# A change to a kernel

A Trainium2 kernel in raw Bass. Each change is traced through the code before it is run; then its result is given, and at the end why.

## The inputs

From the reference program:

~~~python
kernel_name = 'mk_gnn_preln_d4_gnn_r8_d1b5dc'
~~~

The reference program's inputs, by name, type and shape:

~~~text
x: float32 [384, 1024]
src: int32 [6144]
dst: int32 [6144]
edge_type_5: int32 [6144]
edge_type_8: int32 [6144]
edge_weight: float32 [6144]
L0_gnn_edge_type_weights: float32 [4]
L0_gnn_wq: float32 [1024, 1024]
L0_gnn_bq: float32 [1024]
L0_gnn_wk: float32 [1024, 1024]
L0_gnn_bk: float32 [1024]
L0_gnn_wv: float32 [1024, 1024]
L0_gnn_bv: float32 [1024]
L0_gnn_wiq: float32 [1024, 1024]
L0_gnn_biq: float32 [1024]
L0_gnn_wik: float32 [1024, 1024]
L0_gnn_bik: float32 [1024]
L0_gnn_wiv: float32 [1024, 1024]
L0_gnn_biv: float32 [1024]
L0_gnn_wo: float32 [1024, 1024]
L0_gnn_bo: float32 [1024]
L1_gnn_weight: float32 [8, 1024, 1024]
L1_gnn_root: float32 [1024, 1024]
L1_gnn_bias: float32 [1024]
L1_gnn_w_gate: float32 [2048, 1024]
L1_gnn_b_gate: float32 [1024]
L2_gnn_W_self0: float32 [1024, 1024]
L2_gnn_W_neigh0: float32 [1024, 1024]
L2_gnn_b0: float32 [1024]
L2_gnn_W_self1: float32 [1024, 1024]
L2_gnn_W_neigh1: float32 [1024, 1024]
L2_gnn_b1: float32 [1024]
L3_gnn_bias: float32 [1024]
~~~

## The kernel

This version passes the check below. Parts that the changes do not touch are left out, as marked.

~~~python
from contextlib import ExitStack
import concourse.bass as bass
from concourse import mybir
ALU = mybir.AluOpType
ACT = mybir.ActivationFunctionType
AX = mybir.AxisListType
F32 = mybir.dt.float32
F32R = mybir.dt.float32r
I32 = mybir.dt.int32
P = 128
RING = 4
EPS = 1e-5
MASKED = -1e30
def need(eng, sem, value):
    if not (isinstance(value, int) and value <= 0):
        eng.wait_ge(sem, value)
# ... lines 17 to 23 left out
def build(nc, x, src, dst, et5, et8, ew, etw, wq, bq, wk, bk, wv, bv, wiq, biq, wik, bik, wiv, biv,
          wo, bo, rel_w, root, bias1, w_gate, b_gate, w_self0, w_neigh0, b0, w_self1, w_neigh1, b1,
          bias3, out):
    N, D = x.shape
    E = src.shape[0]
# ... lines 29 to 31 left out
    NT = N // P
    KT = D // P
    EC = E // P
    HALF = D // 2
    SCALE = float(DH) ** -0.5
    CHUNKS = EC // R
    LATER = 8.0 * P
    GROUP = 2
    assert N == NT * P and D == KT * P and E == EC * P and DH == 64 and EC == R * CHUNKS
    PIECES = P // 32
    ctx = ExitStack()
    with ctx:
        def sb(name, shape, dt, scope=ctx):
            return scope.enter_context(nc.sbuf_tensor(name, shape, dt))
# ... lines 46 to 48 left out
        ident = sb("ident", [P, P], F32)
# ... lines 50 to 54 left out
        rel_r = sb("rel_r", [P, 2, NT, N], F32R)
        rows_b = sb("rows_b", [P, RING, CHUNKS * P], F32)
        e_col = sb("e_col", [P, 4, EC], F32)
        spare_i = sb("spare_i", [P, 2, EC], I32)
        etw_b = sb("etw_b", [P, 4], F32)
        sp = sb("sp", [P, 6, 4], F32)
        spare = sb("spare", [P, 2, EC], F32)
        order = sb("order", [P, (2 * GROUP - 1) * P], F32)
        same = sb("same", [P, 2, GROUP * P], F32)
        met = sb("met", [P, 2, EC], F32)
        moved = sb("moved", [P, 3, EC], F32)
        picked = sb("picked", [P, 3, CHUNKS], F32)
        edge_val = sb("edge_val", [P, EC], F32)
        type_val = sb("type_val", [P, EC], F32)
        weight_sum = sb("weight_sum", [P, EC], F32)
        cell = sb("cell", [P, 3, EC], I32)
# ... lines 71 to 80 left out
        raw = [sb(f"raw{i}", [P, D], F32) for i in range(RING)]
        whi_all = sb("whi_all", [P, RING, KT, P], F32R)
        wlo_all = sb("wlo_all", [P, RING, KT, P], F32R)
        whi = [whi_all[:, i, :, :] for i in range(RING)]
# ... lines 85 to 87 left out
        whi_row = [w[:, :, :].rearrange("p k n -> p (k n)") for w in whi]
        wlo_row = [w[:, :, :].rearrange("p k n -> p (k n)") for w in wlo]
        graph_base = nc.sbuf_base
        with ExitStack() as scope:
            sb("left_over", [P, (3 * 2 * KT * N - NT * D)], F32, scope)
            h0 = sb("h0", [P, NT, D], F32, scope)
            e_in = sb("e_in", [EC, 4, P], I32, scope)
            e_row = sb("e_row", [EC, 4, P], F32, scope)
        with ExitStack() as scope:
            acts = sb("acts", [P, 4, 2, KT, N], F32R, scope)
        with ExitStack() as scope:
            sb("places_0_2", [P, 3, 2, KT, N], F32R, scope)
            pt = [sb(f"pt_{s}", [P, 2, NT, N], F32R, scope) for s in ("hi", "lo")]
# ... lines 101 to 112 left out
        with ExitStack() as scope:
            sb("place_0", [P, 2, KT, N], F32R, scope)
            wo_t = [sb(f"wo_t_{s}", [P, RING, KT, P], F32R, scope) for s in ("hi", "lo")]
        with ExitStack() as scope:
            u = sb("u", [P, NT, D], F32, scope)
            h_row = [sb(f"h_row_{s}", [P, NT, D], F32R, scope) for s in ("hi", "lo")]
            mean_f = sb("mean_f", [P, 2, N], F32, scope)
            mean = [sb(f"mean_{s}", [P, 2, N], F32R, scope) for s in ("hi", "lo")]
            planes = sb("planes", [P, N], F32R, scope)
            inv = sb("inv", [P, N], F32, scope)
            w3 = [sb(f"w3_{s}", [P, NT, N], F32R, scope) for s in ("hi", "lo")]
            h = sb("h", [P, NT, D], F32, scope)
            h_t = [sb(f"h_t_{s}", [P, KT, N], F32R, scope) for s in ("hi", "lo")]
# ... lines 126 to 129 left out
        mask_d = nc.dram_tensor("mask_d", (N * N + GROUP * P, 1), F32, kind="Internal").ap()
        count_d = nc.dram_tensor("count_d", (R * N * N + GROUP * P, 1), F32, kind="Internal").ap()
        weight_d = nc.dram_tensor("weight_d", (N * N + GROUP * P, 1), F32, kind="Internal").ap()
        def plane(table, r):
            return table[r * N * N:(r + 1) * N * N, 0].rearrange("(t p n) -> p t n", p=P, n=N)
        ps = ctx.enter_context(nc.psum_tensor("ps", [P, 8, 512], F32))
        names = """x_in edges_in etw_in bcol_in brow_in out_stored
# ... lines 137 to 142 left out
            turned turn_hi turn_lo
            tile_turned weight_turned w_hi w_lo w_used out_hi out_lo
# ... lines 145 to 152 left out
        S = {n: sem(n) for n in names}
        raw_in = [sem(f"raw_in{i}") for i in range(RING)]
        rows_in = [sem(f"rows_in{i}") for i in range(RING)]
        mask_scattered = [sem(f"mask_scattered{q}") for q in range(GROUP)]
        counts_added = [sem(f"counts_added{q}") for q in range(GROUP)]
        weights_added = [sem(f"weights_added{q}") for q in range(GROUP)]
        rel_in = [sem(f"rel_in{i}") for i in range(2)]
        x_part = [sem(f"x_part{nt}") for nt in range(NT)]
        v_staged = [sem(f"v_staged_{s}") for s in ("even", "odd")]
        T_WO = 6 * KT
# ... lines 163 to 168 stand in the diff
        T_GX = T_REL + R * KT
        T_GU = T_GX + KT
        T_S0 = T_GU + KT
        T_N0 = T_S0 + KT
        T_S1 = T_N0 + KT
        T_N1 = T_S1 + KT
        T_END = T_N1 + KT
# ... lines 176 to 182 stand in the diff
        START = ((0, 0, KT), (1, 0, KT), (2, 0, KT // 2), (2, KT // 2, KT))
        def start_block(nt, k0, k1):
            return ps[:, 2 + 2 * nt + k0 // 4:2 + 2 * nt + k1 // 4, :].rearrange("p b (k n) -> p (b k) n", n=P)
        H_ALL = (4, 10, 16, 22, 25)
        KEY, REL_KEY, KEY_T, TYPE = range(4)
        def use_of_slot(g, j):
            return (g * (KT // RING) + (j // RING + 1)) * 16 + (PIECES - 1) * 16 * (T_WO // RING)
        def use_in_pieces(g, j):
            return (g * (KT // RING) + (j // RING + 1)) * 16 * PIECES
        def landed(eng, signals, c):
            for q in range(GROUP):
                need(eng, signals[q], 16 * ((c - q + GROUP - 1) // GROUP))
        def others(c):
            g = c // GROUP % (CHUNKS // GROUP)
            return slice(GROUP * P * g, GROUP * P * (g + 1)), slice(P * (GROUP - 1 - c % GROUP),
                                                                    P * (2 * GROUP - 1 - c % GROUP))
        def score_bank(pair, nt):
            return ((4, 2, 4), (2, 0, 2), (0, 2, 0))[min(pair, 2)][nt]
        def place_of_mean(q, k):
            return k % 3 if isinstance(q, int) and q >= R else k % 2
        def sums_of(q, k):
            i = place_of_mean(q, k)
            return mean_f[:, i, :] if i < 2 else sc_more[:, 0, 0, :]
# ... lines 206 to 211 stand in the diff
        @block.sync
        def _(sp_):
            x_rows = x.rearrange("(t p) d -> p t d", p=P)
            for nt in range(NT):
                sp_.dma_start(xres[:, nt, :], x_rows[:, nt, :]).then_inc(x_part[nt], 16)
            def key_rows(s):
                need(sp_, S["rows_free"], s - RING + 1)
                sp_.dma_start(rows_b[:, s % RING, :],
                              rows_d[s // R, s % R * CHUNKS * P:(s % R + 1) * CHUNKS * P].partition_broadcast(P))\
                   .then_inc(rows_in[s % RING], 16)
            def weight_rows(r):
                for f, row in enumerate((rows_d[0], ew)):
                    s = 2 * R + 2 * r + f
                    sp_.wait_ge(S["rows_free"], s - RING + 1)
                    sp_.dma_start(rows_b[:, s % RING, :], row[r * CHUNKS * P:(r + 1) * CHUNKS * P]
                                  .partition_broadcast(P)).then_inc(rows_in[s % RING], 16)
            def relation_counts(r):
# ... lines 229 to 231 left out
                sp_.dma_start(rel_r[:, r % 2, :, :].bitcast(F32), plane(count_d, r)).then_inc(rel_in[r % 2], 16)
            def load(t0, rows_of, n):
                def four(i4):
                    for s in range(RING):
                        t = t0 + i4 + s
                        if t0 >= T_ROOT + RING:
                            sp_.wait_ge(S["w_lo"], t - RING + 1)
# ... lines 239 to 242 left out
                        sp_.dma_start(raw[s][:, :], rows_of(i4 + s)).then_inc(raw_in[s], 16)
# ... lines 244 to 248 left out
            def rows(w):
                return lambda i: w[bass.ds(i * P, P), :]
            def load_in_pieces(g, of_tile, before):
                for j in range(KT):
                    before(g * KT + j)
                    need(sp_, S["tile_turned"], g * KT + j - RING + 1)
                    for b in range(PIECES):
                        sp_.dma_start(raw[j % RING][32 * b:32 * b + 32, :].rearrange("o (c f) -> o c f", c=4),
# ... lines 257 to 279 left out
            for g, w in enumerate((wq, wk, wv)):
                load_in_pieces(g, w.rearrange("(c j o) (b f) -> j b o c f", c=4, j=KT, b=PIECES), tables)
            def stage_v(o):
# ... lines 283 to 285 left out
                need(sp_, S["pv_done"], o - 1)
                sp_.dma_start(v_st[:, o % 2, :, :, d0:d0 + DH].bitcast(F32),
                              v_rows[:, :, :, DH * o:DH * o + DH].bitcast(F32)).then_inc(v_staged[o % 2], 16)
            for g, w in enumerate((wiq, wik, wiv)):
                load_in_pieces(g + 3, w.rearrange("(j c o) (b f) -> j b o c f", j=KT, c=4, b=PIECES), tables)
            landed(sp_, mask_scattered, EC)
            sp_.dma_start(mask[:, :, :], plane(mask_d, 0)).then_inc(S["mask_in"], 16)
            load(T_WO, rows(wo), 1)
# ... lines 294 to 297 left out
            load(T_ROOT, rows(root), 1)
            load(T_ROOT + RING, lambda i: root[bass.ds((i + RING) * P, P), :], 1)
            landed(sp_, counts_added, EC)
# ... lines 301 to 307 left out
            def load_relation(r):
                for k in range(KT):
# ... lines 310 to 313 left out
                    sp_.wait_ge(S["w_lo"], t - RING + 1)
                    sp_.dma_start(raw[k % RING][:, :], rel_w[r, P * k:P * k + P, :]).then_inc(raw_in[k % RING], 16)
# ... lines 316 to 318 left out
            load(T_GU, rows(w_gate), KT // RING)
            landed(sp_, weights_added, EC)
            sp_.dma_start(mask[:, :, :], plane(weight_d, 0)).then_inc(S["weight_in"], 16)
            for t0, w in ((T_S0, w_self0), (T_N0, w_neigh0), (T_S1, w_self1), (T_N1, w_neigh1)):
                load(t0, rows(w), KT // RING)
            out_rows = out.rearrange("(t p) d -> p t d", p=P)
            for signal, nt, cols in (("out_based", 0, slice(N, D)), ("out_based", 1, slice(N, D)),
                                     ("out_done", 0, slice(0, N)), ("out_based", 2, slice(N, D)),
                                     ("out_done", 1, slice(0, N)), ("out_done", 2, slice(0, N))):
                sp_.wait_ge(S[signal], nt + 1)
                sp_.dma_start(out_rows[:, nt, cols], u[:, nt, cols]).then_inc(S["out_stored"], 16)
            sp_.wait_ge(S["out_stored"], 16 * 2 * NT)
        @block.tensor
        def _(pe):
            def turn_edges():
                pe.wait_ge(S["edge_rows"], 1)
# ... lines 335 to 351 stand in the diff
                if j == 0:
                    pe.wait_ge(S["scores_read"], H * NT)
                if j in (2, 3):
                    pe.wait_ge(S["w_lo"], T_WO + j - 1)
                if j == 4:
                    pe.wait_ge(S["pt_lo"], H * NT)
                if j == 5:
                    pe.wait_ge(S["pair_made"], H // 2)
                    pe.wait_ge(S["spread_read"], H // 2)
# ... lines 361 to 368 stand in the diff
                i = 0
                for k in range(KT):
                    if ready:
                        ready(k)
                    for stationary, moving in ((whi, 0), (whi, 1), (wlo, 0)):
                        mm = pe.matmul(ps[:, j % 2, 0:N], stationary[j % RING][:, k, :],
                                       acts[:, a, moving, k, :], start=i == 0, stop=i == 3 * KT - 1)
                        i += 1
                mm.then_inc(S["w_used"], 1)
            pe.wait_ge(S["ident_made"], 2)
            for n, (nt, k0, k1) in enumerate(START):
# ... lines 380 to 382 left out
                for k in range(k0, k1):
                    mm = pe.transpose(ps[:, 2 + 2 * nt + k // 4, P * (k % 4):P * (k % 4) + P],
                                      h0[:, nt, P * k:P * k + P], ident[:, :])
# ... lines 386 to 388 left out
            pe.transpose(ps[:, 2, 0:6 * KT], b_in[:, :], ident[0:6 * KT, 0:6 * KT]).then_inc(S["bcol_made"], 1)
            pe.wait_ge(S["edge_cols"], 1)
            def turned_at(k):
                n = 1 + min(n for n, (nt, k0, k1) in enumerate(START) if nt == NT - 1 and k < k1)
                if k == 0 or n > 1 + min(n for n, (nt, k0, k1) in enumerate(START) if nt == NT - 1 and k - 1 < k1):
# ... lines 394 to 398 left out
            def value_unit(g, n):
                half, nt = divmod(n, NT)
                if nt == 0:
                    pe.wait_ge(S["w_lo"], g * KT + 2 * half + 2)
# ... lines 403 to 406 left out
                slots = slice(2 * half % RING, 2 * half % RING + 2)
# ... lines 408 to 414 left out
                else:
                    mm.then_inc(S["w_used"], 2)
            def scores(pair, nt):
# ... lines 418 to 427 left out
                for n, (a, c) in enumerate(((0, 0), (0, 1), (1, 0))):
                    for e in range(2):
                        d = slice(DH * e, DH * e + DH)
# ... lines 431 to 435 left out
            def turn_probs(o, m):
# ... lines 437 to 441 left out
                for nt in range(NT):
                    mm = pe.transpose(ps[:, 4 + (o * NT + m) % 2, P * nt:P * nt + P],
                                      sc[o % 4][:, nt, P * m:P * m + P], ident[:, :])
# ... lines 445 to 460 left out
            def spread_sums(pair):
# ... lines 462 to 466 left out
                for nt in range(NT):
                    mm = pe.transpose(ps[:, 7, P * nt:P * nt + P], rinv_cols[:, pair % 2, nt, :], ident[:, :])
# ... lines 469 to 512 left out
            def output_blocks(f, nt, blocks):
                for k in blocks:
                    if f == 0 and nt == 0 and k >= KT - 2:
                        pe.wait_ge(S["last_lo"], k - (KT - 3))
                    for a, w in ((0, 0), (0, 1), (1, 0)):
                        weight = (whi_all, wlo_all)[w] if f == 0 else wo_t[w]
# ... lines 519 to 523 left out
                elif k == KT - 1:
                    mm.then_inc(S["w_used"], RING)
            pe.wait_ge(S["pair_lo"], KT - 2)
            pe.wait_ge(S["w_lo"], T_WO + RING)
# ... lines 528 to 539 left out
            pe.wait_ge(S["w_lo"], T_WO + KT)
# ... lines 541 to 554 left out
            def row_block(t, slot, stationary, k, first=False, bank_free=None):
                pe.wait_ge(S["w_lo"], t + 1)
# ... lines 557 to 560 left out
                mm.then_inc(S["w_used"], 1)
            def last_two_blocks(t, one, two, two_ready):
                pe.wait_ge(S["w_lo"], t + 2)
# ... lines 564 to 566 left out
                for nt in range(NT):
                    if nt == NT - 1:
                        mm = row_tile(t, (KT - 2) % RING, *one, nt)
                        mm.then_inc(S["w_used"], 1)
                    mm = row_tile(t + 1, (KT - 1) % RING, *two, nt, last=True)
                    mm.then_inc(S["sum_ready" if nt < NT - 1 else "w_used"], 1)
            def node_by_node(t, blocks, between, halves=False):
                for nt in range(NT):
                    if halves and nt == NT - 1:
                        for f in range(2):
                            for t_k, stationary, k, ready in blocks:
                                for a, weight in ((0, whi_row), (0, wlo_row), (1, whi_row)):
                                    mm = pe.matmul(ps[:, 2 * nt + f, :], stationary[a][:, k, P * nt:P * nt + P],
                                                   weight[t_k % RING][:, HALF * f:HALF * f + HALF], start=False,
                                                   stop=t_k == t + len(blocks) - 1 and a == 1, skip_group_check=True)
                                if f:
                                    mm.then_inc(S["w_used"], 1)
# ... lines 584 to 587 left out
                    for n, (t_k, stationary, k, ready) in enumerate(blocks):
                        if nt == 0:
                            pe.wait_ge(S["w_lo"], t_k + 1)
                            ready()
                        mm = row_tile(t_k, t_k % RING, stationary, k, nt, last=n == len(blocks) - 1)
                        if nt == NT - 1:
                            mm.then_inc(S["w_used"], 1)
# ... lines 595 to 617 left out
            def counts_in(r, i):
                return lambda: pe.wait_ge(rel_in[i], 16 * (r // 2 + 1) if isinstance(r, int) else r * 8 + 16 - 8 * i)
            def own_product(t0, y0, source, q, edges, ready, ahead, bank_free=None):
# ... lines 621 to 623 left out
                def unit(nt):
                    pe.wait_ge(S["h_ready"], h0 + nt + 1)
                    turn_tile(y0 + nt, source, nt)
                for nt in range(NT):
                    if bank_free:
                        bank_free(nt)
                    pe.wait_ge(S["turn_lo"], y0 + nt + 1)
                    for k in range(FIRST):
                        pe.wait_ge(S["w_lo"], t0 + k + 1)
                        mm = row_tile(t0 + k, k % RING, h_t, k, nt, first=k == 0)
                        if nt == NT - 1:
                            mm.then_inc(S["w_used"], 1)
                        if (nt, k) in units:
                            unit(units[nt, k])
                        if nt == NT - 1 and k % 2 == 0:
                            pe.wait_ge(S["h_ready"], H_ALL[max(q - R + 1, 0) + 1])
                            turn(rest + FIRST + k // 2, source, FIRST + k // 2)
                for k in range(FIRST, KT):
                    if k == KT - 1:
                        pe.wait_ge(S["row_lo"], (q - R + 1) * NT + NT if q >= R else NT)
                        start_relation(q, edges, ready, lambda: pe.wait_ge(S["turn_lo"], rest + KT))
                    pe.wait_ge(S["turn_lo"], rest + k + 1)
                    row_block(t0 + k, k % RING, h_t, k)
                    if k + 2 < KT:
                        turn(rest + k + 2, source, k + 2)
# ... lines 649 to 674 left out
            slots = [rel_r[:, i, :, :] for i in range(2)]
            own_product(T_ROOT, Y_H1, h, 0, slots[0], counts_in(0, 0), 0,
# ... lines 677 to 684 left out
            for k in range(KT):
                row_block(T_GX + k, k % RING, h_t, k, first=k == 0,
                          bank_free=(lambda nt: pe.wait_ge(S["u_ready"], 2 * nt + 2)) if k == 0 else None)
                turn(Y_U + k, u, k)
            for k in range(FIRST):
                pe.wait_ge(S["turn_lo"], Y_U + k + 1)
# ... lines 691 to 699 left out
            def turned_u(k):
                return lambda: pe.wait_ge(S["turn_lo"], Y_U + k + 1)
# ... lines 702 to 715 left out
            for nt in range(NT):
                for a, w in ((0, 0), (0, 1), (1, 0)):
                    if w == 0:
                        pe.wait_ge(S["turn_lo" if a else "turn_hi"], Y_H3 + nt + 1)
                    for k in range(NT):
                        mm = pe.matmul(ps[:, nt, 0:N], h_t[a][:, k, P * nt:P * nt + P], w3[w][:, k, :],
# ... lines 722 to 727 left out
        def _(act):
            for f, field in enumerate((src, dst, et8, et5)):
                act.dma_start(e_in[:, f, :], field.rearrange("(c p) -> c p", p=P)).then_inc(S["edges_in"], 16)
            act.wait_ge(S["ones_made"], 1)
            act.activation(std[:, 0, :], epsc[:, :], ACT.Sqrt).then_inc(S["ones_made"], 1)
            act.dma_start(etw_b[:, :], etw.partition_broadcast(P)).then_inc(S["etw_in"], 16)
            def norm_std(n, nt):
                act.wait_ge(S["var_ready"], NT * n + nt + 1)
                act.activation(std[:, nt, :], mv[:, nt, 1:2], ACT.Sqrt, bias=epsc[:, 0:1]).then_inc(S["std_ready"], 1)
            def norm_relu(n, nt, target, parts):
                act.wait_ge(S["shift_ready"], NT * n + nt + 1)
                for part in parts:
                    act.activation(target[:, nt, part], xres[:, nt, part], ACT.Relu, bias=shift[:, nt, :],
# ... lines 741 to 751 stand in the diff
                act.activation(h0[:, nt, :].rearrange("p (f b i) -> p b f i", f=KT, b=4)[:, :, k0:k1],
                               xres[:, nt, :].rearrange("p (b f i) -> p b f i", f=KT, b=4)[:, :, k0:k1],
                               ACT.Relu, bias=shift[:, nt, :], scale=rstd[:, nt, :]).then_inc(S["h_ready"], 1)
            def start_high(n):
                nt, k0, k1 = START[n]
                act.wait_ge(S["start_turned"], n + 1)
                act.activation(acts[:, 0, 0, k0:k1, P * nt:P * nt + P], start_block(nt, k0, k1), ACT.Copy)\
                   .then_inc(S["start_hi"], 1)
            HALVES = [slice(0, HALF), slice(HALF, D)]
            def tile_high(g, j):
                act.wait_ge(S["tile_turned"], g * KT + (j + 1))
                act.wait_ge(S["w_used"], g * KT + (j + 1))
                act.activation(whi[j % RING][:, :, :].rearrange("p f (c o) -> p f c o", c=4), wt_tiles[j % 2],
                               ACT.Copy).then_inc(S["w_hi"], 1)
            def column_high(j):
                act.wait_ge(S["weight_turned"], j + 1)
# ... lines 768 to 775 stand in the diff
                act.wait_ge(S["w_used"], t + 1 if used is None else used)
                act.activation(whi_row[slot], raw[slot][:, :], ACT.Copy).then_inc(S["w_hi"], 1)
            def row_high_at(t, used=None):
                row_high(t, t % RING, use_of_slot(t // KT, t % KT), used)
            act.wait_ge(S["ones_made"], 3)
            norm_std(0, 0)
            norm_relu_0(*START[0])
            norm_std(0, 1)
            norm_relu_0(*START[1])
            start_high(0)
# ... lines 786 to 797 left out
            act.activation(ones_r[:, :], same[:, 0, 0:P], ACT.Copy).then_inc(S["ones_made"], 1)
            act.wait_ge(S["bcol_made"], 1)
            act.activation(bcol[:, :], ps[:, 2, 0:6 * KT], ACT.Copy).then_inc(S["bcol_made"], 1)
            act.wait_ge(S["bcol_made"], 2)
            def eight_tiles(g, a):
                for j in range(KT):
                    tile_high(g, j + 2)
                    act.wait_ge(S["w_used"], g * KT + (j + 1 + W_CREDIT))
                    act.activation(acts[:, a, 0, j, :], ps[:, j % 2, 0:N], ACT.Identity,
                                   bias=bcol[:, bass.ds(g * KT + j, 1)]).then_inc(S["out_hi"], 1)
            def v_high(g, n):
# ... lines 809 to 811 left out
                else:
                    act.wait_ge(S["w_used"], g * KT + 2 * half + 2 + W_CREDIT)
                act.activation(v_rows[:, 0, nt, V_COLS * half:V_COLS * half + V_COLS], ps[:, V_BANK[n % 4], 0:V_COLS],
                               ACT.Copy).then_inc(S["v_hi"], 1)
            def probs_high(o, m):
                need(act, S["pv_done"], o - 1)
                act.wait_ge(S["probs_turned"], o * NT + (m + 1))
                act.activation(pt[0][:, o % 2, m, :], ps[:, 4 + (o * NT + m) % 2, 0:N], ACT.Copy)\
# ... lines 820 to 846 left out
            def read_spread(pair):
                act.wait_ge(S["spread_made"], pair + 1)
                act.activation(o_f[:, pair, :], ps[:, 7, 0:N], ACT.Copy).then_inc(S["spread_read"], 1)
# ... lines 850 to 889 left out
            for s in range(RING):
                row_high_at(T_ROOT + s, T_WO + RING + W_CREDIT)
# ... lines 892 to 894 left out
            def row_parts(n):
                for nt in range(NT):
                    act.wait_ge(S["h_ready"], H_ALL[n + 1])
                    if n == 1:
                        act.wait_ge(S["w_used"], T_S0 + W_CREDIT)
                    if n == 2:
                        act.wait_ge(S["agg_ready"], (KT + 1) * (R + 1))
                    act.activation(h_row[0][:, nt, :], h[:, nt, :], ACT.Copy).then_inc(S["row_hi"], 1)
            def mean_high(q, k):
                act.wait_ge(S["agg_read"], q * (KT + 1) + (k + 2))
                act.activation(mean_of(q, k, 0)[:, 0, :], sums_of(q, k), ACT.Copy).then_inc(S["mean_hi"], 1)
            def own_product(n, t0, q):
                rest = (Y_H1, Y_H2, Y_MID)[n] + NT - FIRST
                for k in range(FIRST, FIRST + 2):
                    turned_high(rest + k, h_t[0][:, k, :])
# ... lines 910 to 912 left out
                row_parts(n)
                turned_high(rest + FIRST + 2, h_t[0][:, FIRST + 2, :])
                turned_high(rest + FIRST + 3, h_t[0][:, FIRST + 3, :])
# ... lines 916 to 918 left out
            def relation(q, t0, last, more=True):
                for k in range(KT):
# ... lines 921 to 925 left out
                    if k < KT - 1:
                        act.wait_ge(S["w_used"], t0 + (k + W_CREDIT))
                        mean_high(q, k + 1)
                if not last:
                    act.wait_ge(S["w_used"], t0 + (KT - 1 + W_CREDIT))
                    mean_high(q + 1, 0)
            def last_relation(q, t0, more):
                for k in range(KT - 1):
                    if k < KT - 2:
                        row_high_at(t0 + k + 2)
                    act.wait_ge(S["w_used"], t0 + (k - 1 + W_CREDIT))
# ... lines 937 to 952 left out
            own_product(0, T_ROOT, 0)
# ... lines 954 to 956 left out
            for k in range(KT):
                row_high_at(T_GX + k + 2)
                turned_high(Y_U + k, u_t[0][:, k, :])
                if k == 0:
                    bias_row(b_gate, "u_ready", 2 * NT)
                    act.wait_ge(S["weight_sums"], EC + S_CREDIT)
# ... lines 963 to 1002 left out
            act.activation(w3[0][:, :, :], mask[:, :, :], ACT.Copy).then_inc(S["w3_hi"], 1)
            last_relation(R + 1, T_N1, False)
            bias_row(bias3, "x_based", NT)
            FIRST_THIRD = [slice(0, N)]
# ... lines 1007 to 1016 left out
        def _(dve):
            link = Chain(dve, S["vec_chain"])
            dve.sem_inc(S["w_used"], W_CREDIT)
# ... lines 1020 to 1058 left out
            def meet(n):
                s, j = divmod(n, CHUNKS)
                f, c = divmod(n, EC)
                if j == 0:
                    dve.wait_ge(rows_in[s % RING], 16 * (s // RING + 1))
                need(dve, S["met_made"], n - 1)
                cols, later = others(c)
                dve.scalar_tensor_tensor(same[:, n % 2, :], rows_b[:, s % RING, cols],
                                         e_col[:, KEY + f, c:c + 1], order[:, later], ALU.is_equal, ALU.mult,
                                         accum_out=met[:, f, c:c + 1]).then_inc(S["met_made"], 1)
                if j == CHUNKS - 1:
                    dve.wait_ge(S["met_made"], n + 1)
# ... lines 1071 to 1083 stand in the diff
                dve.transpose(wt[j % 2], raw[j % RING][:, :]).then_inc(S["tile_turned"], 1)
            def tile_low(g, j):
                dve.wait_ge(S["w_hi"], g * KT + (j + 1))
                dve.tensor_tensor(wlo[j % RING][:, :, :].rearrange("p f (c o) -> p f c o", c=4), wt_tiles[j % 2],
                                  whi[j % RING][:, :, :].bitcast(F32).rearrange("p f (c o) -> p f c o", c=4),
                                  ALU.subtract).then_inc(S["w_lo"], 1)
            def column_low(j):
# ... lines 1091 to 1098 stand in the diff
                dve.tensor_tensor(acts[:, 0, 1, k0:k1, P * nt:P * nt + P], start_block(nt, k0, k1),
                                  acts[:, 0, 0, k0:k1, P * nt:P * nt + P].bitcast(F32), ALU.subtract)\
                   .then_inc(S["start_lo"], 1)
            dve.wait_ge(S["h_ready"], 1)
            turn_tile(0, 0)
            start_low(0)
            dve.wait_ge(S["edges_turned"], 1)
            dve.tensor_copy(e_col[:, :, :], ps[:, 0, 0:4 * EC].rearrange("p (f c) -> p f c", f=4))\
               .then_inc(S["edge_cols"], 1)
            start_low(1)
# ... lines 1109 to 1112 left out
            dve.wait_ge(S["w_lo"], 1)
# ... lines 1114 to 1121 left out
            for nt in range(NT):
                block_of = mask[:, nt, P * nt:P * nt + P]
                dve.scalar_tensor_tensor(block_of, ident[:, :], sp[:, 5, 3:4], block_of, ALU.mult, ALU.add)\
# ... lines 1125 to 1127 left out
            def row_low(t, slot):
                dve.wait_ge(S["w_hi"], t + 1)
                dve.tensor_tensor(wlo_row[slot], raw[slot][:, :], whi_row[slot].bitcast(F32), ALU.subtract)\
                   .then_inc(S["w_lo"], 1)
            def eight_tiles(g, a):
                for j in range(KT):
# ... lines 1134 to 1138 left out
                    dve.scalar_tensor_tensor(acts[:, a, 1, j, :], ps[:, j % 2, 0:N], bcol[:, bass.ds(g * KT + j, 1)],
                                             acts[:, a, 0, j, :].bitcast(F32), ALU.add, ALU.subtract)\
                       .then_inc(S["out_lo"], 1)
            def v_low(n):
                half, nt = divmod(n, NT)
                cols = slice(V_COLS * half, V_COLS * half + V_COLS)
                dve.wait_ge(S["v_hi"], n + 1)
                dve.tensor_tensor(v_rows[:, 1, nt, cols], ps[:, V_BANK[n % 4], 0:V_COLS],
                                  v_rows[:, 0, nt, cols].bitcast(F32), ALU.subtract).then_inc(S["v_lo"], 1)
            def probs_low(o, m):
                dve.wait_ge(S["pt_hi"], o * NT + (m + 1))
                dve.tensor_tensor(pt[1][:, o % 2, m, :], ps[:, 4 + (o * NT + m) % 2, 0:N],
                                  pt[0][:, o % 2, m, :].bitcast(F32), ALU.subtract).then_inc(S["pt_lo"], 1)
            def score_max(o, nt):
                dve.wait_ge(S["scores_ready"], 6 * (o // 2) + 2 * nt + o % 2 + 1)
                need(dve, S["probs_turned"], (o - 3) * NT)
# ... lines 1155 to 1164 left out
            def value_tiles(g):
                met_now = g * KT * 2
                turn_tile(g, 3)
                for n in range(V_UNITS):
                    if n % NT == 0 and n // NT < NT:
                        for j in range(2 * (n // NT) + 2, 2 * (n // NT) + 4):
                            tile_low(g, j)
                            if j + 2 < KT:
                                turn_tile(g, j + 2)
                    v_low(n)
                    if n == 6:
                        dve.wait_ge(S["mask_in"], 16)
# ... lines 1177 to 1193 stand in the diff
            def make_pair(pair):
                dve.wait_ge(S["spread_read"], pair + 1)
                dve.wait_ge(S["pv_done"], 2 * pair + 2)
                dve.tensor_tensor(o_f[:, pair, :], ps[:, 6, 0:N], o_f[:, pair, :], ALU.mult)\
                   .then_inc(S["pair_made"], 1)
            for pair in range(H // 2):
                e, o = 2 * pair, 2 * pair + 1
                more = o + 1 < H
                if pair and more:
# ... lines 1203 to 1206 left out
                if pair:
                    probs_low(e, 0)
                    probs_low(e, 1)
# ... lines 1210 to 1216 left out
                probs_low(e, 2)
                probs_low(o, 0)
# ... lines 1219 to 1222 left out
                probs_low(o, 1)
                if more:
                    score_max(o + 2, 2)
                probs_low(o, 2)
# ... lines 1227 to 1231 left out
            def last_pair_low(pair):
                dve.wait_ge(S["pair_hi"], pair + 1)
                dve.scalar_tensor_tensor(acts[:, 0, 1, pair, :], o_f[:, pair, :], bcol[:, 5 * KT + pair:5 * KT + pair + 1],
                                         acts[:, 0, 0, pair, :].bitcast(F32), ALU.add, ALU.subtract)\
# ... lines 1236 to 1243 left out
            def add_y(f, nt):
                if nt < NT - 1:
                    dve.wait_ge(S["y_made"], (NT - 1) * f + nt + 1)
                else:
                    dve.wait_ge(S["w_used"], T_WO + RING * (f + 1) + W_CREDIT)
                half = slice(HALF * f, HALF * f + HALF)
# ... lines 1250 to 1266 left out
            low_at(T_ROOT)
            low_at(T_ROOT + 1)
            add_y(1, 0)
            y_stats(1, 0)
            def read_sums(q, k):
                dve.wait_ge(S["agg_ready"], q * (KT + 1) + (k + 2))
                need(dve, S["mean_lo"], q * KT + k)
                dve.tensor_tensor(sums_of(q, k), ps[:, 7 - k % 2, 0:N], inv[:, :], ALU.mult)\
                   .then_inc(S["agg_read"], 1)
            def read_counts(q):
                dve.wait_ge(S["agg_ready"], q * (KT + 1) + 1)
                need(dve, S["agg_read"], q * (KT + 1))
# ... lines 1279 to 1282 left out
            def own_product(n, t0, q):
                rest = (Y_H1, Y_H2, Y_MID)[n] + NT - FIRST
                for k in range(FIRST, FIRST + 2):
                    turned_low(rest + k, h_t[1][:, k, :], h_t[0][:, k, :])
# ... lines 1287 to 1289 left out
                turned_low(rest + FIRST + 2, h_t[1][:, FIRST + 2, :], h_t[0][:, FIRST + 2, :])
                turned_low(rest + FIRST + 3, h_t[1][:, FIRST + 3, :], h_t[0][:, FIRST + 3, :])
# ... lines 1292 to 1295 left out
            def sum_weights(r, i, j):
# ... lines 1297 to 1302 left out
                cols, _ = others(j)
                dve.scalar_tensor_tensor(same[:, j % 2, :], rows_b[:, 2 * i, cols], e_col[:, KEY, col],
                                         rows_b[:, 2 * i + 1, cols], ALU.is_equal, ALU.mult,
# ... lines 1306 to 1327 left out
            def sum_of(n, t_last, nt):
                if nt < NT - 1:
                    dve.wait_ge(S["sum_ready"], (NT - 1) * n + nt + 1)
                else:
                    dve.wait_ge(S["w_used"], t_last + 1 + W_CREDIT)
            var_of(1, 0)
            low_at(T_ROOT + 2)
            norm_shift(1, 0)
            low_at(T_ROOT + 3)
# ... lines 1337 to 1347 left out
            own_product(0, T_ROOT, 0)
# ... lines 1349 to 1353 left out
            def add_bias(n, t_last, target, done, tiles=range(NT)):
                for nt in tiles:
                    sum_of(n, t_last, nt)
                    for f in range(2):
                        half = slice(HALF * f, HALF * f + HALF)
                        dve.tensor_tensor(target[:, nt, half], ps[:, 2 * nt + f, :], brow[:, half], ALU.add)\
# ... lines 1360 to 1367 left out
            def gate_of(nt):
                sum_of(1, T_S0 - 1, nt)
                dve.wait_ge(S["gate_sum"], nt + 1)
                for f in range(2):
                    half = slice(HALF * f, HALF * f + HALF)
                    dve.tensor_tensor(h[:, nt, half], ps[:, 2 * nt + f, :], tanh_u[:, nt, half], ALU.mult)\
                       .then_inc(S["gate_product"], 1)
            def add_gated(nt):
                for f in range(2):
                    half = slice(HALF * f, HALF * f + HALF)
# ... lines 1378 to 1417 left out
            dve.tensor_tensor(w3[1][:, :, :], mask[:, :, :], w3[0][:, :, :].bitcast(F32), ALU.subtract)\
# ... lines 1419 to 1421 left out
            def add_half(nt, f):
                half = slice(HALF * f, HALF * f + HALF)
# ... lines 1424 to 1438 left out
            for f, (signal, value) in enumerate((("half_ready", 1), ("w_used", T_END + W_CREDIT))):
# ... lines 1440 to 1452 left out
        def _(pool):
            link = Chain(pool, S["pool_chain"])
            pool.memset(ident[:, :], 0.0).then_inc(S["ident_made"], 1)
            pool.wait_ge(S["ident_made"], 1)
            pool.affine_select(out=ident[:, :], in_=ident[:, :], compare_op=ALU.not_equal, fill=1.0, base=0,
# ... lines 1458 to 1461 left out
            pool.affine_select(out=order[:, :], in_=order[:, :], compare_op=ALU.is_ge, fill=LATER, base=(GROUP - 1) * P,
                               pattern=[[-1, (2 * GROUP - 1) * P]], channel_multiplier=1)\
                .then_inc(S["order_made"], 1)
            for i in range(2):
                link(pool.iota(spare_i[:, i, :], pattern=[[0, EC // GROUP], [P, GROUP]],
# ... lines 1467 to 1471 left out
            for g, b in enumerate((bq, bk, bv, biq, bik, biv)):
# ... lines 1473 to 1477 left out
            pool.tensor_tensor(wlo[0][:, :, :].rearrange("p f (c o) -> p f c o", c=4), wt_tiles[0],
                               whi[0][:, :, :].bitcast(F32).rearrange("p f (c o) -> p f c o", c=4),
                               ALU.subtract).then_inc(S["w_lo"], 1)
            pool.wait_ge(S["edge_cols"], 1)
            for i, (f, of) in enumerate(((KEY, 0), (REL_KEY, 1), (KEY_T, 0))):
                link(pool.tensor_tensor(moved[:, i, :], e_col[:, f, :], spare[:, of, :], ALU.subtract))
# ... lines 1484 to 1489 left out
            def cells(i, f, piece):
                cs = slice(piece * CHUNKS, (piece + 1) * CHUNKS)
                pool.wait_ge(S["met_made"], f * EC + (piece + 1) * CHUNKS)
# ... lines 1493 to 1496 left out
            def scatter_mask(c):
                if c % GROUP == 0:
                    landed(pool, mask_scattered, c)
                pool.indirect_dma_start(mask_d, bass.IndirectOffsetOnAxis(ap=cell[:, 0, c:c + 1], axis=0),
                                        type_val[:, c:c + 1], None).then_inc(mask_scattered[c % GROUP], 16)
                if c % CHUNKS == CHUNKS - GROUP - 1 and c + GROUP + 1 < EC:
                    cells(0, 0, c // CHUNKS + 1)
            def add_counts(c):
                if c == 0:
                    pool.wait_ge(S["tables_zeroed"], 16 * R)
                if c % CHUNKS == 0:
                    cells(1, 1, c // CHUNKS)
                if c % GROUP == 0:
                    landed(pool, counts_added, c)
                pool.indirect_dma_start(count_d, bass.IndirectOffsetOnAxis(ap=cell[:, 1, c:c + 1], axis=0),
                                        met[:, 1, c:c + 1], None, compute_op=ALU.add)\
                    .then_inc(counts_added[c % GROUP], 16)
            for o in range(2):
                d0 = DH * (1 - o)
# ... lines 1516 to 1522 stand in the diff
                link(pool.tensor_tensor(o_f[:, pair, :], o_f[:, pair, :], acts[:, 0, 0, pair, :].bitcast(F32),
                                        ALU.subtract))
# ... lines 1525 to 1530 stand in the diff
            def row_parts(n):
                for nt in range(NT):
                    pool.wait_ge(S["row_hi"], NT * n + nt + 1)
                    pool.tensor_tensor(h_row[1][:, nt, :], h[:, nt, :], h_row[0][:, nt, :].bitcast(F32), ALU.subtract)\
                        .then_inc(S["row_lo"], 1)
            def mean_low(q, k):
                pool.wait_ge(S["mean_hi"], q * KT + (k + 1))
                pool.tensor_tensor(mean_of(q, k, 1)[:, 0, :], sums_of(q, k), mean_of(q, k, 0)[:, 0, :].bitcast(F32),
                                   ALU.subtract).then_inc(S["mean_lo"], 1)
            def count_in(r, nt):
# ... lines 1541 to 1544 left out
                pool.wait_ge(rel_in[r % 2], 16 * (r // 2 + 1))
                pool.tensor_tensor(total_r[:, nt, :], total_r[:, nt, :].bitcast(F32),
                                   rel_r[:, r % 2, nt, :].bitcast(F32), ALU.add).then_inc(S["total_made"], 1)
            def add_weights(c):
                if c % CHUNKS == 0:
                    cells(2, 0, c // CHUNKS)
                pool.wait_ge(S["weight_sums"], c + 1 + S_CREDIT)
                if c % GROUP == 0:
                    landed(pool, weights_added, c)
                pool.indirect_dma_start(weight_d, bass.IndirectOffsetOnAxis(ap=cell[:, 2, c:c + 1], axis=0),
                                        weight_sum[:, c:c + 1], None, compute_op=ALU.add)\
                    .then_inc(weights_added[c % GROUP], 16)
            def sum_planes(q, counts):
                if q:
                    pool.wait_ge(S["agg_ready"], (q - 1) * (KT + 1) + 1)
# ... lines 1560 to 1568 stand in the diff
            mean_low(0, 0)
            for r in range(R):
                for k in range(KT):
                    if r < R - 1 or k < KT - 1:
                        mean_low(r, k + 1)
                    if k < NT:
                        count_in(r, k)
                    if k < CHUNKS:
                        add_weights(r * CHUNKS + k)
                    if k == KT - 3 and r + 1 < R:
                        pool.wait_ge(rel_in[(r + 1) % 2], 16 * ((r + 1) // 2 + 1))
                        sum_planes(r + 1, rel_r[:, (r + 1) % 2, :, :])
                    if k == KT - 3 and r + 1 == R:
                        pool.wait_ge(S["total_made"], NT * (R + 1))
                        sum_planes(R, total_r)
# ... lines 1584 to 1586 left out
            for nt in range(NT):
                pool.wait_ge(S["u_tanh"], nt + 1)
                link(pool.tensor_tensor(tanh_u[:, nt, :], tanh_u[:, nt, :], h[:, nt, :], ALU.subtract))
                link(pool.tensor_tensor(h[:, nt, :], tanh_u[:, nt, :], brow[:, :], ALU.mult))
                pool.tensor_tensor(xres[:, nt, :], xres[:, nt, :], h[:, nt, :], ALU.add).then_inc(S["gate_sum"], 1)
            row_parts(1)
            for k in range(KT):
                mean_low(R, k)
            row_parts(2)
# ... lines 1596 to 1627 left out
~~~

## The check

Each version is built for the chip and then run in the instruction-level simulator with its race detector on. The run must end, and the outputs must be finite and agree with the reference within bounds. A version can fail by a data race, a semaphore race, a deadlock, NaN or inf, wrong values, a read of memory that it has not written, or a refusal by the build. The simulator fills memory that was never written with NaN and refuses most reads of bytes that still belong to an earlier tile. The race detector takes semaphore waits and drains, with what follows from them, as order. Queue order serves between TensorE's matmuls and transposes, except in the row-tile case below; on another engine it does not order a compute instruction's write after an earlier compute instruction's read, whatever the distance. It also counts as data races, when nothing orders them, two engines on one PSUM bank and 32-partition quadrant, reads included; two matmuls from different row tiles of one tiling mode into one bank and quadrant; and two Pool instructions in which different Q7 cores both read or both write the same 16 partitions, the cores being counted from each operand's start partition. A wait on an engine's compute instruction covers its earlier compute instructions. Most reads of SBUF or PSUM bytes last written under another tensor's name are refused, padding included.

## Change 1, to the kernel above

~~~diff
--- before.py
+++ after.py
@@ -163,6 +163,7 @@
         V_UNITS = NT * KT // 2
         V_COLS = 2 * P
         V_BANK = (0, 1, 6, 7)
+        ROWS = P // 2
         WO_BANK = (0, 2, 0, 2, 4, 6, 4, 6)
         T_ROOT = 7 * KT
         T_REL = T_ROOT + KT
@@ -176,7 +177,8 @@
         W_CREDIT = RING
         O_CREDIT = 2
         S_CREDIT = 2
-        PAIR_AFTER = (17, 19, 21, 25, 27, 29)
+        PAIR_AFTER = (35, 37, 39, 43, 45, 47)
+        MASK_ALONE = 2 * EC // 3
         FIRST = KT // 2
         TURNS = NT + KT - FIRST
         Y_H1, Y_U, Y_H2, Y_MID, Y_H3 = 0, TURNS, TURNS + KT, 2 * TURNS + KT, 3 * TURNS + KT
@@ -206,6 +208,12 @@
         def mean_of(q, k, a):
             i = place_of_mean(q, k)
             return mean[a][:, i:i + 1, :] if i < 2 else rel_r[:, 0, 1 + a:2 + a, :]
+        def turned_blocks(n):
+            return ps[:, 6:8, 0:ROWS * n].rearrange("p f (b n) -> p b f n", n=ROWS)
+        def in_halves(blocks):
+            return blocks.rearrange("p b (f n) -> p b f n", f=2)
+        def in_blocks(row):
+            return row.rearrange("p (b f n) -> p b f n", f=2, n=ROWS)
         def hold(eng):
             eng.sem_inc(S["held_vec"] if eng is nc.vector else S["held_pool"], 1)
         block = ctx.enter_context(nc.Block())
@@ -335,17 +343,20 @@
                 for f in range(4):
                     mm = pe.transpose(ps[:, 0, EC * f:EC * f + EC], e_row[:, f, :], ident[0:EC, 0:EC])
                 mm.then_inc(S["edges_turned"], 1)
+            HALF_ROWS = (slice(0, ROWS), slice(ROWS, P))
             def turn(y, source, f):
-                need(pe, S["turn_lo"], y - 1)
+                need(pe, S["turn_lo"], y)
                 for nt in range(NT):
-                    mm = pe.transpose(ps[:, 6 + y % 2, P * nt:P * nt + P],
-                                      source[:, nt, P * f:P * f + P], ident[:, :])
+                    for i, rows in enumerate(HALF_ROWS):
+                        mm = pe.transpose(ps[:, 6 + i, ROWS * nt:ROWS * nt + ROWS],
+                                          source[rows, nt, P * f:P * f + P], ident[rows, rows])
                 mm.then_inc(S["turned"], 1)
             def turn_tile(y, source, nt, blocks=FIRST):
-                need(pe, S["turn_lo"], y - 1)
+                need(pe, S["turn_lo"], y)
                 for k in range(blocks):
-                    mm = pe.transpose(ps[:, 6 + y % 2, P * k:P * k + P],
-                                      source[:, nt, P * k:P * k + P], ident[:, :])
+                    for i, rows in enumerate(HALF_ROWS):
+                        mm = pe.transpose(ps[:, 6 + i, ROWS * k:ROWS * k + ROWS],
+                                          source[rows, nt, P * k:P * k + P], ident[rows, rows])
                 mm.then_inc(S["turned"], 1)
             def turn_output(j):
                 pe.wait_ge(raw_in[j % RING], use_of_slot(6, j))
@@ -361,8 +372,10 @@
                 if j > 5:
                     pe.wait_ge(S["w_lo"], T_WO + j - 1)
                 for k in range(KT):
-                    mm = pe.transpose(ps[:, WO_BANK[j] + k // 4, P * (k % 4):P * (k % 4) + P],
-                                      raw[j % RING][:, P * k:P * k + P], ident[:, :])
+                    for f in range(2):
+                        rows = slice(ROWS * f, ROWS * f + ROWS)
+                        mm = pe.transpose(ps[:, WO_BANK[j] + f, ROWS * k:ROWS * k + ROWS],
+                                          raw[j % RING][rows, P * k:P * k + P], ident[rows, rows])
                 mm.then_inc(S["weight_turned"], 1)
             def column_tile(g, j, a, ready=None):
                 pe.wait_ge(S["w_lo"], g * KT + (j + 1))
@@ -741,11 +754,10 @@
                                    scale=rstd[:, nt, :]).then_inc(S["h_ready"], 1)
             def turned_high(y, target):
                 act.wait_ge(S["turned"], y + 1)
-                act.activation(target, ps[:, 6 + y % 2, 0:N], ACT.Copy).then_inc(S["turn_hi"], 1)
+                act.activation(in_blocks(target), turned_blocks(NT), ACT.Copy).then_inc(S["turn_hi"], 1)
             def tile_turned_high(y, nt, blocks=FIRST):
                 act.wait_ge(S["turned"], y + 1)
-                act.activation(h_t[0][:, 0:blocks, P * nt:P * nt + P],
-                               ps[:, 6 + y % 2, 0:P * blocks].rearrange("p (k n) -> p k n", n=P), ACT.Copy)\
+                act.activation(in_halves(h_t[0][:, 0:blocks, P * nt:P * nt + P]), turned_blocks(blocks), ACT.Copy)\
                    .then_inc(S["turn_hi"], 1)
             def norm_relu_0(nt, k0, k1):
                 act.wait_ge(S["shift_ready"], nt + 1)
@@ -768,8 +780,9 @@
                 if j < RING:
                     act.wait_ge(S["w_used"], T_WO + (j + 1))
                 b = WO_BANK[j]
-                act.activation(whi[j][:, :, :] if j < RING else wo_t[0][:, j - RING, :, :],
-                               ps[:, b:b + 2, :].rearrange("p b (k n) -> p (b k) n", n=P), ACT.Copy)\
+                target = whi[j] if j < RING else wo_t[0][:, j - RING, :, :]
+                act.activation(target.rearrange("p k (f n) -> p k f n", f=2),
+                               ps[:, b:b + 2, :].rearrange("p f (k n) -> p k f n", n=ROWS), ACT.Copy)\
                    .then_inc(S["w_hi"], 1)
             def row_high(t, slot, use, used=None):
                 act.wait_ge(raw_in[slot], use)
@@ -1071,13 +1084,14 @@
                     dve.sem_inc(S["rows_free"], 1)
             def turned_low(y, target, hi):
                 dve.wait_ge(S["turn_hi"], y + 1)
-                dve.tensor_tensor(target, ps[:, 6 + y % 2, 0:N], hi.bitcast(F32), ALU.subtract).then_inc(S["turn_lo"], 1)
+                dve.tensor_tensor(in_blocks(target), turned_blocks(NT), in_blocks(hi).bitcast(F32), ALU.subtract)\
+                   .then_inc(S["turn_lo"], 1)
             def tile_turned_low(y, nt, blocks=FIRST):
                 dve.wait_ge(S["turn_hi"], y + 1)
                 cols = slice(P * nt, P * nt + P)
-                dve.tensor_tensor(h_t[1][:, 0:blocks, cols],
-                                  ps[:, 6 + y % 2, 0:P * blocks].rearrange("p (k n) -> p k n", n=P),
-                                  h_t[0][:, 0:blocks, cols].bitcast(F32), ALU.subtract).then_inc(S["turn_lo"], 1)
+                dve.tensor_tensor(in_halves(h_t[1][:, 0:blocks, cols]), turned_blocks(blocks),
+                                  in_halves(h_t[0][:, 0:blocks, cols]).bitcast(F32), ALU.subtract)\
+                   .then_inc(S["turn_lo"], 1)
             def turn_tile(g, j):
                 need(dve, S["w_lo"], g * KT + (j - 1))
                 dve.wait_ge(raw_in[j % RING], use_in_pieces(g, j))
@@ -1091,8 +1105,10 @@
                 dve.wait_ge(S["w_hi"], T_WO + (j + 1))
                 b = WO_BANK[j]
                 hi, lo = (whi[j], wlo[j]) if j < RING else [w[:, j - RING, :, :] for w in wo_t]
-                dve.tensor_tensor(lo[:, :, :], ps[:, b:b + 2, :].rearrange("p b (k n) -> p (b k) n", n=P),
-                                  hi[:, :, :].bitcast(F32), ALU.subtract).then_inc(S["w_lo"], 1)
+                dve.tensor_tensor(lo.rearrange("p k (f n) -> p k f n", f=2),
+                                  ps[:, b:b + 2, :].rearrange("p f (k n) -> p k f n", n=ROWS),
+                                  hi.rearrange("p k (f n) -> p k f n", f=2).bitcast(F32), ALU.subtract)\
+                   .then_inc(S["w_lo"], 1)
             def start_low(n):
                 nt, k0, k1 = START[n]
                 dve.wait_ge(S["start_hi"], n + 1)
@@ -1177,17 +1193,17 @@
                     if 6 <= n < 6 + NT:
                         score_max(0, n - 6)
                         score_max(1, n - 6)
-                    for n_met in range((1, 1, 2)[n % NT]):
+                    for n_met in range((2, 1, 1, 2, 1, 1, 2, 1, 1, 2, 2, 0)[n]):
                         meet(met_now)
                         met_now += 1
                     if n == V_UNITS - 2:
                         dve.wait_ge(S["w_lo"], g * KT + KT)
                         score_max(2, 0)
                         score_max(3, 0)
+                probs_low(0, 0)
+                probs_low(0, 1)
                 invert_sums(0)
                 invert_sums(1)
-                probs_low(0, 0)
-                probs_low(0, 1)
             for g in range(5):
                 eight_tiles(g, g + 1 if g < 3 else g - 3)
             value_tiles(5)
@@ -1516,7 +1532,7 @@
                 pool.memset(v_st[:, o, :, :, d0:d0 + DH].bitcast(F32), 0.0).then_inc(S["v_cleared"], 1)
             cells(0, 0, 0)
             pool.wait_ge(S["mask_based"], 16)
-            for c in range(EC):
+            for c in range(MASK_ALONE):
                 scatter_mask(c)
             def pair_low(pair):
                 pool.wait_ge(S["pair_hi"], pair + 1)
@@ -1525,6 +1541,9 @@
                 pool.tensor_scalar(acts[:, 0, 1, pair, :], o_f[:, pair, :], bcol[:, 5 * KT + pair:5 * KT + pair + 1],
                                    None, ALU.add).then_inc(S["pair_lo"], 1)
             for c in range(EC):
+                if c % GROUP == 0:
+                    for m in range(MASK_ALONE + c, min(MASK_ALONE + c + GROUP, EC)):
+                        scatter_mask(m)
                 add_counts(c)
                 if c in PAIR_AFTER:
                     pair_low(PAIR_AFTER.index(c))
@@ -1560,9 +1579,10 @@
                 link(pool.tensor_tensor(planes[:, :], counts[:, 0, :].bitcast(F32), counts[:, 1, :].bitcast(F32), ALU.add))
                 pool.tensor_tensor(planes[:, :], planes[:, :].bitcast(F32), counts[:, 2, :].bitcast(F32), ALU.add)\
                     .then_inc(S["planes_made"], 1)
+            pool.wait_ge(rel_in[0], 16)
+            pool.wait_ge(S["w_used"], T_ROOT + W_CREDIT)
+            sum_planes(0, rel_r[:, 0, :, :])
             row_parts(0)
-            pool.wait_ge(rel_in[0], 16)
-            sum_planes(0, rel_r[:, 0, :, :])
             for nt in range(NT):
                 pool.sem_inc(S["total_made"], 1)
             pool.wait_ge(S["weights_zeroed"], 16)
~~~

### Trace

1. The diff in order.
 - Constants: `ROWS = P // 2` is new, `PAIR_AFTER` moves later, and `MASK_ALONE = 2 * EC // 3` is new.
 - Helpers: `turned_blocks`, `in_halves` and `in_blocks` are added.
 - PE: `turn` and `turn_tile` write banks 6 and 7 in 64-row halves and need `turn_lo` at y. `turn_output` splits the same way over `WO_BANK[j] + f`.
 - ACT and DVE: the readers of those banks take the new layout.
 - DVE: the `meet` counts change in `value_tiles`, and `probs_low(0, 0/1)` goes before `invert_sums`.
 - Pool: the last mask scatters interleave with `add_counts`, and `sum_planes(0)` goes before `row_parts(0)` behind a new `w_used` wait.

2. Sizes. `START` gives NT=3 and N=384. Two full banks of `KT*64 = 512` columns give KT=8 and D=1024. `H_ALL` and the relation loop fit this. The DVE meets number 16 per g, so 6 g give 96 = 2*EC, and EC=48. `MASK_ALONE` is then 32. `PAIR_AFTER` (17..29 before, 35..47 now) fits c < 48.

3. Is the half transpose legal and correct? The input `source[rows, nt, P*f:...]` is [64,128] and the identity `ident[rows, rows]` is [64,64] from the same start partition, 0 or 64. The output is [128,64], K=64. The lower half goes to bank 6 at `64*nt`, the upper to bank 7 at the same columns. Element (b,f,n) sits in bank 6+f at 64b+n. `turned_blocks` yields (p,b,f,n), and `in_blocks` splits a row of 384 as b*128+f*64+n, so the order agrees. `in_halves` gives (b,f,n) as well. Three free dimensions are already used by `tile_low` on the same kind of instruction. Each slot is fp32, so PSUM reads are aligned.

4. Do two row tiles meet in one bank? In `turn`, `turn_tile` and `turn_output`, half 0 always takes the even bank and half 1 the odd one. The Trainium skill's PSUM page calls different row tiles in one bank a collision; here the banks differ. The increment sits on the last transpose only, and a wait on an engine's compute instruction covers its earlier compute instructions. This closes.

5. `turn_output`, j=0..7: the bank pair is b and b+1 as before. `column_high` views `ps[:, b:b+2, :]` as (p,k,f,n) against a target split with f=2, and `column_low` matches. The waits before j=0 and j=2 to 7 cover the whole pair as they did.

6. Each turn now overwrites both banks. y=0 adds bank 7: its last writer is `turn_output(7)`, read by `w_lo` T_WO+8, and PE waits on `T_WO + KT` before the root stage. y=7 (`Y_U`) adds bank 6, which the last relation filled at k=7, since `read_sums` reads `7 - k % 2`. PE's product of that block needs its `mean_lo`, which follows `mean_hi` and `agg_read`. The products come before `turn(Y_U)`. The exact PE line of that wait is left out. Turn to turn, `need(turn_lo, y)` covers the reader of y-1.

7. After the turns, `start_relation` writes these banks behind `turn_lo >= rest + KT`. With rest = Y-1 that is Y+7, every turn of the stage. Could it write one bank before that wait? Its body is left out. The old last turns were y=6 (bank 6) and y=21 (bank 7), so the same body had to guard both.

8. Does the stricter need deadlock? In `own_product`, the turn at k=4 needs `rest+6`, and k=5 waits for that value first thing. The same holds at k=5 and 6. The turn at (2,0) needs Y+3, already waited. The turn at (2,2) needs the one from (2,0) lowered; ACT and DVE do that first in their `own_product`. In the GX loop, turn k needs turn k-1 lowered. ACT before it does `row_high_at(T_GX + k + 1)`, needing real `w_used` up to T_GX+k-2, which PE has issued. ACT's waits at k=0 (`u_ready`, `weight_sums`) rest on DVE work without a later turn in the printed part. Turns issued ahead in the omitted `between` hooks cannot be traced.

9. Meets: the new tuple sums to 16, as 4*(1+1+2) did. Cumulative 2,3,4,6,7,8,10,11,12,14,16,16 is never behind the old. The 11th meet, which opens slice 15, moves from n=8 to n=7. By n=3 DVE has turned tiles 6 and 7, so the sync queue is not held by `tile_turned`. No cycle shows.

10. `probs_low(0, 0)` before `invert_sums`: it waits for `pt_hi` 1 and 2, from ACT after PE's transposes of unscaled probabilities `sc`. The inverted sums feed `spread_sums`, a separate PE step. Whether PE puts that step before the second transpose is left out; the work itself does not need it.

11. Mask scatters: c=0 issues 32 and 33, c=14 issues 46 and 47, and c>=16 none, so 32..47 each go once. Even m falls on `c % GROUP == 0`, so `landed` values stay regular. `scatter_mask(33)` and `(39)` make pieces 6 and 7. DVE waits on `mask_in` at n=6 of g=5. Before that Pool needs `cells(1,1,2)` at c=12, `met_made` 48+18=66, and DVE has done 80 meets by then. `tables_zeroed` is raised in omitted sync lines, apparently in `tables`, before the mask load. `pair_low` first waits at c=35, after every scatter. cells 0 and 1 use separate indices of `cell`.

12. `sum_planes(0)` early: `planes` starts at 12+24+3+6 = 45 KiB past `graph_base`. `wo_t_lo` runs from 24+16=40 to 56 KiB, so the bytes alias. The last reader is the f=1 output product, whose final increment brings real `w_used` to T_WO+8 = T_ROOT; with the credit of 4 that is exactly the added wait. The older `acts` place is read by PE earlier. `rel_r` is filled, by `rel_in[0] >= 16`. Does `row_parts(0)` now wait in a cycle? PE wants `row_lo` 3 at k=7 of the root stage. `rel_in[0]` needs the counts and the root loads up to t=63, which need `w_lo` 60, tiles lowered before that point. No cycle.

13. Weighing: no fault follows from printed lines. The riskiest new accesses are the early write of `planes` over `wo_t_lo`, closed by `pe`'s `w_used` at `T_ROOT + W_CREDIT`, and each turn's second bank, closed from turn to turn by `need(pe, S["turn_lo"], y)`. The residual risk is a deadlock through turns issued ahead. The forecast is a pass.

Verdict before the run: it passes the check (chance of passing: 77 in 100).

### Result

The version passed the check. It also gave the right result on a Trainium2 chip.

## Why change 1 passed

A near version failed with a data race:

~~~text
RaceCondition: Single-core race (core 0)
WRITE(planes) without proper synchronization with prior op READ(wo_t_lo) which is PE instruction #1997, but this WRITE is only synchronized with PE instructions through #1957.
Prior Instruction I-3003 :  PE Matmult out=[dt.float32@ps_set+2560:[[4096, 128], [1, 512]]] in=[dt.float32r@wo_t_lo_set+256:[[4096, 128], [1024, 4], [1, 128]], dt.float32r@acts_set+1024:[[24576, 128], [1, 128]]] start_tensor_calc=False stop_tensor_calc=False tile_size=(128, 128) tile_position=(0, 0) 
[cut]
~~~

From that version to this one:

~~~diff
--- before.py
+++ after.py
@@ -1581,4 +1581,5 @@
                     .then_inc(S["planes_made"], 1)
             pool.wait_ge(rel_in[0], 16)
+            pool.wait_ge(S["w_used"], T_ROOT + W_CREDIT)
             sum_planes(0, rel_r[:, 0, :, :])
             row_parts(0)
~~~

The easiest place to break is Pool's early `sum_planes(0, rel_r[:, 0, :, :])`. `planes` starts 12+24+3+6 = 45 KiB past `graph_base`, and `wo_t_lo` occupies 40 to 56 KiB there, so the first write of `planes` lands on weights that PE reads.

Before the change, `row_parts(0)` came first. Its `row_hi` wait follows ACT's wait on `h_ready`. That leads back to the finished output product, likely through DVE's `add_y` and its `w_used` wait; part of that chain is left out.

With the order swapped, `rel_in[0]` says that the counts have landed, but not that the f=1 product is finished. The near version shows this: Pool's write of `planes` was ordered through PE #1957, while the `wo_t_lo` matmul is #1997. That matmul's operands decode to bank 5 (2560/512), k=2 and nt=2, so it is the f=1 product.

The single added line `pool.wait_ge(S["w_used"], T_ROOT + W_CREDIT)` closes it. It waits for 56+4 = 60, the value `add_y(1, 2)` uses: `T_WO + RING * (f + 1) + W_CREDIT` = 48+8+4. By the check's rule, a wait on an engine's compute instruction covers its earlier compute instructions.

From turn to turn, the second bank is held by `need(pe, S["turn_lo"], y)`, and the 64-row halves go to separate banks.

The trace in hindsight. Step 12 decided it: it found `planes` at 45 KiB inside `wo_t_lo` and tied the added wait to the last reader, which the near version's message confirms.

Step 8 is false in "The same holds at k=5 and 6": under `if k + 2 < KT` only k=4 and k=5 turn a block, and k=6 turns none.

Steps 6, 7, 8, 10, 11 and 12 rested partly on left-out lines: the product's `mean_lo` wait, the body of `start_relation`, the `between` hooks, the place of the spread step, where `tables_zeroed` is raised, and part of `output_blocks` and its calls. The pass settles in the simulator that no deadlock or race arises there. The chip run separately gave the right result.

To carry over. When a write into a reused SBUF range is moved ahead of another step on its engine, list the waits that step supplied, compute the byte overlap with the old tensor, and check that a wait reaches that tensor's last reader, counting any semaphore credit.
